# A change to a kernel

A Trainium2 kernel in raw Bass. Each change is traced through the code before it is run; then its result is given, and at the end why.

## The inputs

From the reference program:

~~~python
kernel_name = 'mk_cond_seq_d2_seqx_r2_ed7e4c'
~~~

The reference program's inputs, by name, type and shape:

~~~text
x: float32 [128, 128, 1024]
itok_B_1_2: int32 [128]
L0_cond_W_down: float32 [3, 1024, 512]
L0_cond_b_down: float32 [3, 512]
L0_cond_W_up: float32 [3, 512, 1024]
L0_cond_b_up: float32 [3, 1024]
L0_cond_gamma: float32 [3, 1024]
L0_cond_beta: float32 [3, 1024]
L1_cond_W_down: float32 [3, 1024, 512]
L1_cond_b_down: float32 [3, 512]
L1_cond_W_up: float32 [3, 512, 1024]
L1_cond_b_up: float32 [3, 1024]
L1_cond_ln_w: float32 [3, 1024]
L1_cond_ln_b: float32 [3, 1024]
~~~

## The kernel

This version passes the check below. Parts that the changes do not touch are left out, as marked.

~~~python
import concourse.bass as bass
import numpy as np
from concourse import mybir
from contextlib import ExitStack
NB = 128
H = 1024
K = 512
NP = NB // 2 + 1
NSLOT = 2 * NP
NPH = 2 * NP
XB = 6
M = 6
EPS = 1e-5
class Pair:
    def __init__(self, c, j=None):
        self.c, self.j = c, j
    def __add__(self, d):
        return Pair(self.c + d, self.j)
    def exists(self):
        return self.j is not None or 0 <= self.c < NPH
    def first(self):
        return self.j is None and self.c == 0
    def last(self):
        return self.j is None and self.c == NPH - 1
    def layer(self):
        return int(self.c >= NP)
    def times(self, per, plus=0):
        n = per * self.c + plus
        return n if self.j is None else self.j * (per * M) + n
    def slot(self, e):
        return 2 * (self.c % (XB // 2)) + e
    def lap(self, n):
        k = self.c // n + 1
        return k if self.j is None else self.j * (M // n) + k
def routed_adapters(nc, x, xB, itok, Wd, bd, Wu, bu, ga, be, out):
    fp32 = mybir.dt.float32
    fp32r = mybir.dt.float32r
    i32 = mybir.dt.int32
    ALU = mybir.AluOpType
    ACT = mybir.ActivationFunctionType
    ctx = ExitStack()
    with ctx:
        def sb(name, shape, dt=fp32):
            return ctx.enter_context(nc.sbuf_tensor(name, shape, dt))
        def pb(name, shape):
            return ctx.enter_context(nc.psum_tensor(name, shape, fp32))
        def sem(name):
            return ctx.enter_context(nc.semaphore(name))
# ... lines 49 to 55 left out
        cbd = sb("cbd", [128, K])
        cbu = sb("cbu", [128, H])
# ... lines 58 to 80 left out
        c_first = sb("c_first", [1, 1], i32)
        c_q = sb("c_q", [1, NPH + 2], i32)
        c_new = sb("c_new", [1, NPH + 1], i32)
        c_near = sb("c_near", [1, NPH + 2], i32)
        c_far = sb("c_far", [1, NPH + 2], i32)
        rf, tf, kf, rq = (xt[:, 0, (NB + 1) * n:(NB + 1) * (n + 1)] for n in range(4))
        less, z0, z1 = (xt[:, 1, NB * n:NB * (n + 1)] for n in range(3))
        m0, m1, oneh = (xt[:, 2, NSLOT * n:NSLOT * (n + 1)] for n in range(3))
        pD = [pb("pD0", [128, K]), pb("pD1", [128, K])]
        bX = [pb("bX0", [128, K]), pb("bX1", [128, K])]
        bZ = pb("bZ", [128, K])
# ... lines 92 to 96 left out
        io = xt[:, 5, 0:NSLOT + 1].bitcast(i32)
        htok = nc.dram_tensor("htok", [2, 128, K], fp32).ap()
        mid = nc.dram_tensor("mid", [NSLOT, 128, H], fp32).ap()
        s_it, s_io, s_id, s_p, s_first, s_oh, s_pc, s_ctl, s_far = (sem(n) for n in (
            "s_it", "s_io", "s_id", "s_p", "s_first", "s_oh", "s_pc", "s_ctl", "s_far"))
        s_rd0 = [sem(f"s_rd0{k}") for k in range(4)]
        s_rd = sem("s_rd")
        s_ru = sem("s_ru")
        f_rd = sem("f_rd")
        f_ru = sem("f_ru")
        s_bd = sem("s_bd")
        s_bu = sem("s_bu")
        s_gb = sem("s_gb")
        s_bz = sem("s_bz")
        s_cb = sem("s_cb")
        s_cg = sem("s_cg")
        s_seen = sem("s_seen")
        s_alone = sem("s_alone")
        s_zero = sem("s_zero")
        s_bits = sem("s_bits")
        s_wdh = sem("s_wdh")
        s_wdl = sem("s_wdl")
        s_wd = [sem(f"s_wd{k}") for k in range(2)]
        s_wuh = sem("s_wuh")
        s_wul = sem("s_wul")
        s_wu = [sem(f"s_wu{k}") for k in range(2)]
        s_sub = sem("s_sub")
        s_xq = [sem(f"s_xq{k}") for k in range(2)]
        s_x = [sem(f"s_x{k}") for k in range(XB)]
# ... lines 126 to 129 left out
        s_sd = sem("s_sd")
# ... lines 131 to 152 left out
        def count(eng, s, p, per, plus):
            if p.exists():
                eng.wait_ge(s, p.times(per, plus))
        def steps(eng, body, low, high, ahead, behind):
            for first in (behind, NP + 5):
                for c in range(low, first):
                    body(Pair(c))
                turns = (first // NP * NP + NP - ahead - first) // M
                with eng.Fori(0, turns) as j:
                    for m in range(M):
                        body(Pair(first + m, j))
                low = first + M * turns
            for c in range(low, high):
                body(Pair(c))
        def halves(begin, end):
            def body(i):
                end(i + -1)
                begin(i)
            return body
        def plain_steps(eng, body, low, high):
            for c in range(low, M):
                body(Pair(c))
# ... lines 175 to 180 left out
        def blocks_landed(eng, p, e):
            if p.layer() == 0:
                eng.wait_ge(s_xq[e], p.times(16, 16))
            else:
                eng.wait_ge(s_xq[e], p.times(64, 64 - 48 * NP))
        def turned(eng, p, e):
            eng.wait_ge(s_T, p.times(2, e + 1 - 2 * NP))
        def when(eng, flags, p, do):
            if p.exists() and not p.first():
                with eng.If(eng.value_load(flags[0:1, bass.ds(p.times(1), 1)], min_val=0, max_val=1) == 1):
                    do(p)
        def when_new(eng, p, do):
            if p.first():
                do(p)
            else:
                when(eng, c_new, p, do)
        class Phases:
            def __init__(self, eng, name, begun=0):
                self.eng = eng
                self.reg = eng.alloc_register(name)
                eng.reg_mov(self.reg, begun)
            def next(self):
                before = self.eng.snap(self.reg)
                self.eng.reg_add(self.reg, self.reg, 1)
                return before
        def fetch_down(eng, row, c):
            eng.wait_ge(f_rd, c + 1)
            eng.dma_start(rwd[:, :, :].rearrange("p k n -> p (k n)"), Wd[row, :, :].rearrange("a p n -> (a p) n"))\
               .then_inc(s_rd, 16)
        def fetch_up(eng, row, c):
            eng.wait_ge(f_ru, c + 1)
            eng.dma_start(rwu[:, :, :, :, :].rearrange("p g c n k -> p (g c n k)"),
                          Wu[row, :, :].rearrange("a p n -> (a p) n")).then_inc(s_ru, 16)
# ... lines 214 to 217 left out
        def _(eng):
# ... lines 219 to 221 left out
            def adapter(p):
                return bass.ds(eng.value_load(c_q[0:1, bass.ds(p.times(1), 1)], min_val=0, max_val=5), 1)
# ... lines 224 to 230 left out
            def up_biases(p):
                row = adapter(p)
                count(eng, s_sz, p + -1, 1, 1)
                eng.dma_start(cbu[:, :], bu[row, :].broadcast_to([128, H])).then_inc(s_bu, 16)
# ... lines 235 to 239 left out
            def load_blocks(p, e):
                if not p.exists():
                    return
                if p.layer() == 0:
                    o = item(p, e)
                    count(eng, s_xl, p + -1, 2, e + 1)
                    eng.dma_start(xq[:, e, :, :].rearrange("p b n -> p (b n)"),
                                  xB[bass.ds(o, 1), :, :].rearrange("a p n -> (a p) n")).then_inc(s_xq[e], 16)
                else:
                    o = p.times(2, e - 2 * NP)
                    if (p + -1).layer() == 0:
                        count(eng, s_xl, p + -1, 2, e + 1)
                    else:
                        turned(eng, p + -1, e)
                    for a in range(4):
                        eng.dma_start(xq[32 * a:32 * a + 32, e, :, :],
                                      mid[bass.ds(o, 1), :, 256 * a:256 * a + 256]
                                      .rearrange("a (b j) n -> (a j) b n", j=32)).then_inc(s_xq[e], 16)
            def load_rows(p, e):
                if p.exists():
                    k = p.slot(e)
                    o = item(p, e) if p.layer() == 0 else p.times(2, e - 2 * NP)
                    if (p + -3).exists():
                        eng.wait_ge(s_st[k], (p + -3).lap(3) * 16)
                    eng.dma_start(xt[:, k, :], (x if p.layer() == 0 else mid)[bass.ds(o, 1), :, :]
                                  .rearrange("a p n -> (a p) n")).then_inc(s_x[k], 16)
# ... lines 266 to 277 left out
            def store(p, e):
                if p.last():
                    store_last(p, e)
                elif p.exists():
                    k = p.slot(e)
                    o = p.times(2, e) if p.layer() == 0 else item(p, e)
                    if p.layer() == 1 and e == 1:
                        eng.wait_ge(s_st[p.slot(0)], p.lap(3) * 16)
                        eng.sem_inc(s_alone, 1)
                    count(eng, s_o, p, 2, e + 1)
                    eng.dma_start((mid if p.layer() == 0 else out)[bass.ds(o, 1), :, :].rearrange("a p n -> (a p) n"),
                                  xt[:, k, :]).then_inc(s_st[k], 16)
            def store_h(p, e):
                if p.exists():
                    if (p + -1).exists():
                        eng.wait_ge(s_hq[e], (p + -1).times(64, 64))
                        eng.sem_inc(s_alone, 1)
                    count(eng, s_hg, p, 2, e + 1)
                    eng.dma_start(htok[e, :, :], hg[:, e, :]).then_inc(s_hs[e], 16)
            def load_h(p, e):
                if p.exists():
                    count(eng, s_H, p + -1, 2, e + 1)
                    eng.sem_inc(s_alone, 1)
                    eng.wait_ge(s_hs[e], p.times(16, 16))
                    for a in range(4):
                        eng.dma_start(hq[32 * a:32 * a + 32, e, :, :],
                                      htok[e, :, 128 * a:128 * a + 128].rearrange("(b j) n -> j b n", j=32))\
                           .then_inc(s_hq[e], 16)
            eng.wait_ge(s_first, 1)
            row = bass.ds(eng.value_load(c_first[0:1, 0:1], min_val=0, max_val=2), 1)
            eng.dma_start(cbd[:, :], bd[row, :].broadcast_to([128, K])).then_inc(s_bd, 16)
            eng.wait_ge(f_rd, 1)
            for q in range(4):
                eng.dma_start(rwd[:, 2 * q:2 * q + 2, :].rearrange("p k n -> p (k n)"),
                              Wd[row, :, 2 * K * q:2 * K * q + 2 * K].rearrange("a p n -> (a p) n")).then_inc(s_rd0[q], 16)
            eng.wait_ge(s_ctl, 1)
            def step(i):
                u, v, w, z = i + -3, i + -1, i + -2, i + -4
                load_h(v, 0)
                store_h(v, 1)
                load_blocks(i + 1, 1)
                load_h(v, 1)
                if not (i + 1).first():
                    when_new(eng, i + 1, down_bias)
                load_rows(w, 0)
                load_rows(w, 1)
                store(z, 0)
                store_h(i, 0)
                load_blocks(i + 2, 0)
                store(z, 1)
                when_new(eng, u, gains)
                if i.first():
                    up_biases(i)
                if not v.first():
                    when_new(eng, v, up_biases)
            steps(eng, step, -1, NPH + 4, 2, 6)
            for k in range(4):
                p = Pair(NPH - 3 + k // 2)
                eng.wait_ge(s_st[p.slot(k % 2)], p.lap(3) * 16)
# ... lines 337 to 339 left out
        def _(eng):
            eng.iota(io[:, 0:NSLOT], pattern=[[1, NSLOT]], base=0, channel_multiplier=0).then_inc(s_io, 1)
            eng.iota(io[:, NSLOT:NSLOT + 1], pattern=[[1, 1]], base=0, channel_multiplier=1).then_inc(s_io, 1)
            eng.memset(mhalf[:, :], -0.5).then_inc(s_id, 1)
            eng.memset(rooth[:, :], float(H) ** 0.5).then_inc(s_id, 1)
            eng.memset(zero[:, :], 0.0).then_inc(s_zero, 1)
            eng.wait_ge(s_id, 2)
            eng.wait_ge(s_ctl, 1)
            pg = Phases(eng, "pl_gb")
            def take_gb(p):
                eng.wait_ge(s_gb, pg.next() * 32 + 32)
                eng.sem_inc(s_seen, 1)
            def norm(p):
# ... lines 353 to 360 left out
            def norm_last(p, e):
                n = 2 * (p.c % 2) + e
                count(eng, s_var, p, 1, e + 1)
                eng.tensor_tensor(rstd[:, n:n + 1], var[:, n:n + 1], mhalf[:, 0:1], ALU.pow).then_inc(s_rs, 1)
                count(eng, s_rs, p, 2, 2 * e + 1)
                eng.tensor_tensor(rstd[:, n:n + 1], rstd[:, n:n + 1], rooth[:, 0:1], ALU.mult).then_inc(s_rs, 1)
            def shift(p, e):
                if p.exists():
                    k = p.slot(e)
                    count(eng, s_z, p, 2, e + 1)
                    eng.tensor_tensor(xt[:, k, :], xt[:, k, :], cgb[:, 1, :], ALU.add).then_inc(s_o, 1)
            def sums(p):
                if p.exists():
                    a1, a2 = hT[:, 0, 0:256], hT[:, 0, 256:512]
                    b1, b2 = hT[:, 1, 0:256], hT[:, 1, 256:512]
                    count(eng, s_hl, p + -1, 4, 3)
                    count(eng, s_H, p, 2, 2)
                    eng.tensor_tensor(cs[:, 0, :], b1, b2, ALU.add).then_inc(s_S, 1)
                    count(eng, s_S, p, 4, 1)
                    eng.tensor_tensor(cs[:, 1, :], cs[:, 0, :], a1, ALU.subtract).then_inc(s_S, 1)
                    eng.tensor_tensor(cs[:, 2, :], a1, b1, ALU.subtract).then_inc(s_S, 1)
                    count(eng, s_S, p, 4, 2)
                    eng.tensor_tensor(cs[:, 3, :], a2, cs[:, 1, :], ALU.subtract).then_inc(s_S, 1)
            def step(i):
                w, z = i + -2, i + -4
                sums(w)
                if z.exists():
                    when_new(eng, z, take_gb)
                    eng.sem_inc(s_cg, 1)
                if z.last():
                    norm_last(z, 0)
                    norm_last(z, 1)
                else:
                    norm(z)
                    shift(z, 0)
                    shift(z, 1)
            plain_steps(eng, step, 0, NPH + 4)
        @block.tensor
        def _(eng):
            eng.wait_ge(s_zero, 1)
            for bank in pD:
                last = eng.matmul(bank[:, :], zero[:, 0:128], zero[:, 0:K], start=True, stop=True)
            last.then_inc(s_bits, 1)
            eng.wait_ge(s_oh, 2)
            eng.matmul(pC[0:1, 0:NSLOT], jf[:, :], oneh[:, :], start=True, stop=True)
            eng.matmul(pC[0:1, NSLOT:2 * NSLOT], rf[:, NB:NB + 1], oneh[:, :], start=False, stop=True,
                       skip_group_check=True).then_inc(s_pc, 1)
            for bank in bX + [bZ]:
                last = eng.matmul(bank[:, :], zero[:, 0:128], zero[:, 0:K], start=True, stop=True)
            last.then_inc(s_bits, 1)
            def down(i, e, q):
                if i.exists():
# ... lines 413 to 421 left out
                    if e == 1:
                        last.then_inc(s_Db, 1)
                    elif q == 3:
                        last.then_inc(s_Da, 1)
            def product(u, n, left, bank, start=False):
                if u.exists():
                    count(eng, s_wu[n // 4], u, 1, 1)
                    for c in range(2):
                        for m, (a, w) in enumerate(((hh, wuh), (hh, wul), (hl, wuh))):
                            last = eng.matmul(bank[:, :], a[:, left, 128 * c:128 * c + 128], w[:, n, c, :],
                                              start=(start and c == 0 and m == 0), stop=(c == 1 and m == 2),
                                              skip_group_check=True)
                    last.then_inc(s_P, 1)
            def step(i):
                u = i + -3
                X = bX[u.c % 2]
                count(eng, s_hl, u, 4, 1)
                count(eng, s_sx, u, 1, 1)
                product(u, 0, 0, X)
                down(i, 0, 0)
                count(eng, s_hl, u, 4, 2)
                count(eng, s_sz, u, 1, 1)
                product(u, 1, 1, bZ)
                down(i, 0, 1)
                count(eng, s_v, u, 7, 1)
                product(u, 2, 2, X)
                down(i, 0, 2)
                count(eng, s_hl, u, 4, 3)
                count(eng, s_v, u, 7, 2)
                product(u, 3, 4, bZ)
                down(i, 0, 3)
                count(eng, s_v, u, 7, 3)
                product(u, 4, 3, X)
                down(i, 1, 0)
                count(eng, s_hl, u, 4, 4)
                count(eng, s_v, u, 7, 4)
                product(u, 5, 5, bZ, True)
                down(i, 1, 1)
                count(eng, s_v, u, 7, 5)
                product(u, 6, 6, X)
                down(i, 1, 2)
                down(i, 1, 3)
            plain_steps(eng, step, 0, NPH + 3)
        @block.scalar
        def _(eng):
            eng.wait_ge(s_id, 2)
            eng.activation(gelu_set[:, :], mhalf[:, :], ACT.Gelu)
            eng.wait_ge(s_ctl, 1)
            eng.wait_ge(s_far, 1)
            fd = Phases(eng, "ac_fd", 1)
            fu = Phases(eng, "ac_fu", 1)
            pd = [Phases(eng, f"ac_pd{g}") for g in range(2)]
            pg = [Phases(eng, f"ac_pu{g}") for g in range(2)]
            def adapter(p):
                return bass.ds(eng.value_load(c_q[0:1, bass.ds(p.times(1), 1)], min_val=0, max_val=5), 1)
            def load_down(p):
                fetch_down(eng, adapter(p), fd.next())
            def load_up(p):
                fetch_up(eng, adapter(p), fu.next())
            def high_wd(p, c, q):
                count(eng, s_Db, p + -1, 4, q + 1)
                if p.first():
                    eng.wait_ge(s_rd0[q], 16)
                else:
                    eng.wait_ge(s_rd, c * 16)
                eng.activation(wdh[:, 2 * q:2 * q + 2, :], rwd[:, 2 * q:2 * q + 2, :], ACT.Copy).then_inc(s_wdh, 1)
            def take_wd_0(p):
                c = pd[0].next()
                high_wd(p, c, 0)
                high_wd(p, c, 1)
                eng.wait_ge(s_bd, c * 16 + 16)
                eng.sem_inc(s_seen, 1)
            def take_wd_1(p):
                c = pd[1].next()
                high_wd(p, c, 2)
                high_wd(p, c, 3)
            def high_wu(n, block):
                eng.activation(wuh[:, n, :, :], block, ACT.Copy).then_inc(s_wuh, 1)
            def take_wu_0(p):
                c = pg[0].next()
                count(eng, s_P, p + -1, 7, 4)
                eng.wait_ge(s_ru, c * 16 + 16)
                high_wu(0, b11)
                eng.wait_ge(s_sub, c * 4 + 1)
                high_wu(1, b12)
                eng.wait_ge(s_sub, c * 4 + 2)
                high_wu(2, t2)
                high_wu(3, b22)
            def take_wu_2(p):
                c = pg[1].next()
                eng.wait_ge(s_sub, c * 4 + 4)
                count(eng, s_P, p + -1, 7, 7)
                high_wu(4, b11)
                high_wu(5, b21)
                high_wu(6, t4)
            def high_x(p, e):
                if p.exists():
                    if p.layer() == 0:
                        blocks_landed(eng, p, e)
                        src = xq[:, e, :, :].rearrange("p b n -> p (b n)")
                    else:
                        turned(eng, p, e)
                        src = xT[:, :]
                    if e == 0:
                        count(eng, s_Da, p + -1, 1, 1)
                    else:
                        count(eng, s_Db, p + -1, 4, 4)
                    eng.activation(xh[:, e, :], src, ACT.Copy).then_inc(s_xh, 1)
            def gelu(p, e):
                if p.exists():
                    if e == 0:
                        count(eng, s_Da, p, 1, 1)
                    else:
                        count(eng, s_Db, p, 4, 4)
                    if (p + -1).exists():
                        eng.wait_ge(s_hs[e], (p + -1).times(16, 16))
                    eng.activation(hg[:, e, :], pD[e][:, :], ACT.Gelu).then_inc(s_hg, 1)
            def seed_d(p, e):
                if p.exists():
                    if p.first():
                        eng.wait_ge(s_bits, 1)
                    count(eng, s_hg, p + -1, 2, e + 1)
                    eng.activation(pD[e][:, :], cbd[:, :], ACT.Copy).then_inc(s_sd, 1)
            def seed_x(p):
                if p.exists():
                    if p.first():
                        eng.wait_ge(s_bits, 2)
                    count(eng, s_cb, p, 1, 1)
                    count(eng, s_v, p + -2, 7, 7)
                    eng.activation(bX[p.c % 2][:, :], cbu[:, 0:K], ACT.Copy).then_inc(s_sx, 1)
            def seed_z(p):
                if p.exists():
                    if p.first():
                        eng.wait_ge(s_bits, 2)
                    count(eng, s_cb, p, 1, 1)
                    count(eng, s_v, p + -1, 7, 6)
                    eng.activation(bZ[:, :], cbu[:, K:H], ACT.Copy).then_inc(s_sz, 1)
            def high_h(w, g):
                u = w + -1
                if w.exists():
                    count(eng, s_P, u, 7, 2 * g + 1)
                    if g == 0:
                        count(eng, s_H, w, 2, 1)
                        dst, src = hh[:, 0, :], hT[:, 0, 0:256]
                    elif g == 3:
                        count(eng, s_H, w, 2, 2)
                        dst, src = hh[:, 5:7, :], hT[:, :, 256:512]
                    else:
                        count(eng, s_S, w, 4, 2 * g)
                        dst, src = hh[:, 2 * g - 1:2 * g + 1, :], cs[:, 2 * g - 2:2 * g, :]
                    eng.activation(dst, src, ACT.Copy).then_inc(s_hh, 1)
            def square(u, e, m):
                if u.exists():
                    b = u.c % 2
                    n = 2 * b + e
                    k = 2 * e + m
                    if m == 0:
                        count(eng, s_nm, u, 2, e + 1)
                    count(eng, s_sq, u, 4, k)
                    eng.activation(junk[:, :], xt[:, u.slot(e), K * m:K * m + K], ACT.Square, bias=nmean[:, n:n + 1],
                                   accum_out=ssq[:, b, m, e:e + 1]).then_inc(s_sq, 1)
            def normal(p, e):
                if p.exists() and not p.last():
                    n, k = 2 * (p.c % 2) + e, p.slot(e)
                    count(eng, s_rs, p, 2, 2)
                    count(eng, s_n, p, 2, e + 1)
                    eng.activation(xt[:, k, :], xt[:, k, :], ACT.Copy, scale=rstd[:, n:n + 1]).then_inc(s_z, 1)
            def begin(i):
                when_new(eng, i, take_wd_1)
                high_x(i, 1)
                gelu(i + -1, 1)
                seed_d(i, 1)
                high_h(i + -2, 0)
                if i.first():
                    fetch_up(eng, adapter(i), 0)
                when_new(eng, i + -3, take_wu_2)
                if i.j is None and i.c == 2:
                    take_wu_0(Pair(0))
                when(eng, c_near, i + -2, load_up)
                when(eng, c_far, i, load_up)
                when(eng, c_near, i + 1, load_down)
                when(eng, c_far, i + 2, load_down)
            def end(i):
                u, w = i + -3, i + -2
                high_h(w, 1)
                normal(u + -1, 0)
                high_x(i + 1, 0)
                gelu(i, 0)
                high_h(w, 2)
                when(eng, c_new, w, take_wu_0)
                when_new(eng, i + 1, take_wd_0)
                seed_d(i + 1, 0)
                normal(u + -1, 1)
                seed_x(w)
                seed_z(w)
                square(u, 0, 0)
                square(u, 0, 1)
                high_h(w, 3)
                square(u, 1, 0)
                square(u, 1, 1)
            steps(eng, halves(begin, end), -1, NPH + 5, 0, 5)
        @block.vector
        def _(eng):
            chain = [0]
            def link(ins):
                chain[0] += 1
                ins.then_inc(s_p, 1)
                eng.wait_ge(s_p, chain[0])
            n0, n1, par0, par1, own, pos, edge = (ct[:, n:n + 1] for n in range(7))
            eng.sem_inc(f_rd, 1)
            eng.sem_inc(f_ru, 1)
            eng.wait_ge(s_it, 32)
            eng.wait_ge(s_io, 2)
            eng.tensor_copy(jf[:, :], io[:, NSLOT:NSLOT + 1]).then_inc(s_oh, 1)
            link(eng.tensor_scalar(tf[:, :], it[:, :], 0.0, 3.0, ALU.is_lt, ALU.mult))
            link(eng.tensor_tensor(tf[:, :], tf[:, :], it[:, :], ALU.add))
            link(eng.tensor_scalar(rf[:, :], tf[:, :], 0.0, 2.0, ALU.max, ALU.min))
            eng.tensor_copy(c_first[:, :], rf[0:1, 0:1]).then_inc(s_first, 1)
            link(eng.tensor_scalar(rq[:, :], rf[:, :], rf[:, 0:1], None, ALU.subtract))
            link(eng.tensor_scalar(tf[:, :], rq[:, :], 0.0, 3.0, ALU.is_lt, ALU.mult))
# ... lines 642 to 657 left out
            link(eng.tensor_copy(ct[:, 2:4], ci[:, :]))
            eng.tensor_scalar(m0[:, :], io[:, 0:NSLOT], n0, par0, ALU.is_ge, ALU.mult).then_inc(s_p, 1)
            chain[0] += 1
            link(eng.tensor_scalar(edge, n1, n0, par0, ALU.add, ALU.add))
            eng.tensor_tensor(m0[:, :], io[:, 0:NSLOT], m0[:, :], ALU.subtract).then_inc(s_p, 1)
            chain[0] += 1
            link(eng.tensor_scalar(m1[:, :], io[:, 0:NSLOT], edge, par1, ALU.is_ge, ALU.mult))
            link(eng.tensor_tensor(m0[:, :], m0[:, :], m1[:, :], ALU.subtract))
            eng.tensor_scalar(oneh[:, :], m0[:, :], float(NB - 1), pos, ALU.min, ALU.is_equal).then_inc(s_oh, 1)
            eng.wait_ge(s_pc, 1)
            heads = pC[0:1, NSLOT:2 * NSLOT].rearrange("p (n two) -> p n two", two=2)[:, :, 0]
            eng.tensor_copy(c_ord[:, :], pC[0:1, 0:NSLOT])
# ... lines 670 to 672 left out
            link(eng.tensor_scalar(c_q[:, NP:NPH], heads, 3.0, None, ALU.add))
            eng.tensor_tensor(c_new[:, 1:NPH], c_q[:, 1:NPH], c_q[:, 0:NPH - 1], ALU.not_equal).then_inc(s_ctl, 1)
            eng.wait_ge(s_ctl, 1)
            eng.memset(c_near[:, 0:1], 0)
            eng.memset(c_near[:, NPH:NPH + 2], 0)
            eng.memset(c_far[:, NPH:NPH + 2], 0)
            eng.tensor_tensor(c_near[:, 1:2], c_new[:, 1:2], c_new[:, 0:1], ALU.min)
            link(eng.tensor_tensor(c_near[:, 2:NPH], c_new[:, 1:NPH - 1], c_new[:, 0:NPH - 2], ALU.max))
            link(eng.tensor_tensor(c_near[:, 2:NPH], c_near[:, 2:NPH], c_new[:, 2:NPH], ALU.min))
            eng.tensor_tensor(c_far[:, 0:NPH], c_new[:, 0:NPH], c_near[:, 0:NPH], ALU.subtract).then_inc(s_far, 1)
            eng.wait_ge(s_far, 1)
            pd = [Phases(eng, f"ve_pd{g}") for g in range(2)]
            pt = Phases(eng, "ve_pt")
            pg = [Phases(eng, f"ve_pu{g}") for g in range(2)]
            def low_wd(c, q):
                eng.wait_ge(s_wdh, c * 4 + (q + 1))
                s = slice(2 * q, 2 * q + 2)
                eng.tensor_tensor(wdl[:, s, :], rwd[:, s, :], wdh[:, s, :].bitcast(fp32), ALU.subtract)\
                   .then_inc(s_wdl, 1)
            def take_wd_0(p):
                c = pd[0].next()
                low_wd(c, 0)
                low_wd(c, 1)
                eng.wait_ge(s_wdl, c * 4 + 2)
                eng.sem_inc(s_seen, 1)
            def take_wd_1(p):
                c = pd[1].next()
                low_wd(c, 2)
                low_wd(c, 3)
                eng.wait_ge(s_wdl, c * 4 + 4)
                eng.sem_inc(f_rd, 1)
            def low_wu(c, n, block):
                eng.wait_ge(s_wuh, c + (n + 1))
                eng.tensor_tensor(wul[:, n, :, :], block, wuh[:, n, :, :].bitcast(fp32), ALU.subtract)\
                   .then_inc(s_wul, 1)
            def factors(p):
                c = pt.next()
                eng.wait_ge(s_ru, c * 16 + 16)
                eng.tensor_tensor(b12, b12, b11, ALU.subtract).then_inc(s_sub, 1)
                eng.wait_ge(s_sub, c * 4 + 1)
                eng.tensor_tensor(t2, b22, b12, ALU.subtract).then_inc(s_sub, 1)
                eng.wait_ge(s_sub, c * 4 + 2)
                eng.tensor_tensor(t4, b21, t2, ALU.subtract).then_inc(s_sub, 1)
            def take_wu_0(p):
                c = pg[0].next()
                eng.wait_ge(s_bu, c * 16 + 16)
                eng.tensor_tensor(cbu[:, K:H], cbu[:, K:H], cbu[:, 0:K], ALU.subtract).then_inc(s_bz, 1)
                low_wu(c * 7, 0, b11)
                low_wu(c * 7, 1, b12)
                low_wu(c * 7, 2, t2)
                low_wu(c * 7, 3, b22)
                eng.wait_ge(s_wul, c * 7 + 1)
                eng.tensor_tensor(b11, t2, b11, ALU.subtract).then_inc(s_sub, 1)
                eng.wait_ge(s_wul, c * 7 + 4)
                eng.sem_inc(s_seen, 1)
                eng.wait_ge(s_bz, c + 1)
                eng.sem_inc(s_seen, 1)
            def take_wu_2(p):
                c = pg[1].next()
                low_wu(c * 7, 4, b11)
                low_wu(c * 7, 5, b21)
                low_wu(c * 7, 6, t4)
                eng.wait_ge(s_wul, c * 7 + 7)
                eng.sem_inc(f_ru, 1)
            def ready(p, s):
                if p.exists():
                    eng.sem_inc(s, 1)
            def transpose_x(p, e):
                if p.exists() and p.layer() == 1:
                    blocks_landed(eng, p, e)
                    if e == 0:
                        count(eng, s_xl, p + -1, 2, 2)
                    else:
                        count(eng, s_xl, p, 2, 1)
                    eng.transpose(xT[:, :].rearrange("p (k b j) -> p k b j", b=4, j=32),
                                  xq[:, e, :, :].rearrange("p b (k i) -> p k b i", i=32)).then_inc(s_T, 1)
            def low_x(p, e):
                if p.exists():
                    src = xT[:, :] if p.layer() == 1 else xq[:, e, :, :].rearrange("p b n -> p (b n)")
                    count(eng, s_xh, p, 2, e + 1)
                    eng.tensor_tensor(xl[:, e, :], src, xh[:, e, :].bitcast(fp32), ALU.subtract).then_inc(s_xl, 1)
            def transpose_h(p, e):
                if p.exists():
                    eng.wait_ge(s_hq[e], p.times(64, 64))
                    count(eng, s_S, p + -1, 4, 4)
                    count(eng, s_hl, p + -1, 4, 4)
                    eng.transpose(hT[:, e, :].rearrange("p (k b j) -> p k b j", b=4, j=32),
                                  hq[:, e, :, :].rearrange("p b (k i) -> p k b i", i=32)).then_inc(s_H, 1)
            def low_h(w, g):
                if w.exists():
                    if g == 0:
                        blocks, src = hl[:, 0, :], hT[:, 0, 0:256]
                        high = hh[:, 0, :]
                    elif g == 3:
                        blocks, src, high = hl[:, 5:7, :], hT[:, :, 256:512], hh[:, 5:7, :]
                    else:
                        n = 2 * g - 1
                        blocks, high = hl[:, n:n + 2, :], hh[:, n:n + 2, :]
                        src = cs[:, n - 1:n + 1, :]
                    count(eng, s_hh, w, 4, g + 1)
                    eng.tensor_tensor(blocks, src, high.bitcast(fp32), ALU.subtract).then_inc(s_hl, 1)
            def half(u, e, n):
                return xt[:, u.slot(e), K * n:K * n + K]
            def onto(u, n, bank, e, m):
                if u.exists():
                    if n < 3:
                        eng.wait_ge(s_x[u.slot(e)], u.lap(3) * 16)
                    count(eng, s_P, u, 7, n)
                    eng.tensor_tensor(half(u, e, m), bank[:, :], half(u, e, m), ALU.add).then_inc(s_v, 1)
            def last_onto(u, n, bank, e, m, after):
                if u.exists():
                    b = u.c % 2
                    if after is not None:
                        count(eng, s_v, u, 7, after)
                    count(eng, s_P, u, 7, n)
                    eng.scalar_tensor_tensor(out=half(u, e, m), in0=bank[:, :], scalar=1.0, in1=half(u, e, m),
                                             op0=ALU.mult, op1=ALU.add,
                                             accum_out=ys[:, b, 2 * e + m:2 * e + m + 1]).then_inc(s_v, 1)
            def mean(u, e, n):
                if u.exists():
                    b = u.c % 2
                    count(eng, s_v, u, 7, n)
                    eng.tensor_scalar(nmean[:, 2 * b + e:2 * b + e + 1], ys[:, b, 2 * e:2 * e + 1],
                                      ys[:, b, 2 * e + 1:2 * e + 2], -1.0 / H, ALU.add, ALU.mult).then_inc(s_nm, 1)
            def variance(u):
                if u.exists():
                    b = u.c % 2
                    count(eng, s_sq, u, 4, 4)
                    eng.scalar_tensor_tensor(out=var[:, 2 * b:2 * b + 2], in0=ssq[:, b, 0, :], scalar=H * EPS,
                                             in1=ssq[:, b, 1, :], op0=ALU.add, op1=ALU.add).then_inc(s_var, 1)
            def scale(u, e):
                if u.exists():
                    n, k = 2 * (u.c % 2) + e, u.slot(e)
                    count(eng, s_sq, u, 4, 2 * e + 2)
                    count(eng, s_cg, u, 1, 1)
                    eng.scalar_tensor_tensor(out=xt[:, k, :], in0=xt[:, k, :], scalar=nmean[:, n:n + 1],
                                             in1=cgb[:, 0, :], op0=ALU.add, op1=ALU.mult).then_inc(s_n, 1)
# ... lines 810 to 814 left out
            def finish(u, e):
                n, k = 2 * (u.c % 2) + e, u.slot(e)
                count(eng, s_n, u, 2, e + 1)
                count(eng, s_rs, u, 2, 2 * e + 2)
                for m in range(2):
                    h = slice(K * m, K * m + K)
                    eng.scalar_tensor_tensor(out=xt[:, k, h], in0=xt[:, k, h], scalar=rstd[:, n:n + 1],
                                             in1=cgb[:, 1, h], op0=ALU.mult, op1=ALU.add).then_inc(s_f, 1)
            def last_rows(u):
                variance_last(u, 0)
                scale(u, 0)
                variance_last(u, 1)
                finish(u, 0)
                scale(u, 1)
                finish(u, 1)
            def begin(i):
                u, w = i + -3, i + -2
                transpose_h(w, 0)
                transpose_h(w, 1)
                when_new(eng, i, take_wd_1)
                ready(i, s_wd[1])
                onto(u, 1, bX[u.c % 2], 0, 0)
                low_x(i, 1)
                onto(u, 2, bZ, 1, 1)
                low_h(w, 0)
                if i.j is None and i.c == 2:
                    take_wu_0(Pair(0))
            def end(i):
                u, w = i + -3, i + -2
                X = bX[u.c % 2]
                if (u + -1).last():
                    last_rows(u + -1)
                    return
                if u.last():
                    variance(u + -1)
                onto(u, 3, X, 0, 1)
                when_new(eng, u, take_wu_2)
                ready(u, s_wu[1])
                when(eng, c_near, w, factors)
                if not u.last():
                    variance(u + -1)
                scale(u + -1, 0)
                scale(u + -1, 1)
                low_h(w, 1)
                last_onto(u, 4, bZ, 0, 1, 3)
                transpose_x(i + 1, 0)
                last_onto(u, 5, X, 1, 1, 2)
                low_x(i + 1, 0)
                last_onto(u, 6, bZ, 0, 0, 1)
                mean(u, 0, 6)
                when(eng, c_new, w, take_wu_0)
                ready(w, s_cb)
                ready(w, s_wu[0])
                transpose_x(i + 1, 1)
                when(eng, c_far, i + -1, factors)
                when_new(eng, i + 1, take_wd_0)
                ready(i + 1, s_wd[0])
                low_h(w, 2)
                last_onto(u, 7, X, 1, 0, None)
                mean(u, 1, 7)
                low_h(w, 3)
                if i.j is None and i.c == 1:
                    factors(Pair(0))
            steps(eng, halves(begin, end), -1, NPH + 5, 0, 5)
_OUT = ((NB, 128, H), "float32")
def kernel(x, itok_B_1_2, L0_cond_W_down, L0_cond_b_down, L0_cond_W_up, L0_cond_b_up, L0_cond_gamma, L0_cond_beta,
           L1_cond_W_down, L1_cond_b_down, L1_cond_W_up, L1_cond_b_up, L1_cond_ln_w, L1_cond_ln_b):
# ... lines 882 to 898 left out
    for name, a in given.items():
        a = np.ascontiguousarray(a)
        arrays[f"in_{name}"] = a
        args.append(nc.dram_tensor(f"in_{name}", a.shape, mybir.dt.from_np(a.dtype), kind="ExternalInput").ap())
    out = nc.dram_tensor("out_0", _OUT[0], mybir.dt.from_np(np.dtype(_OUT[1])), kind="ExternalOutput").ap()
# ... lines 904 to 907 left out
~~~

## The check

Each version is built for the chip and then run in the instruction-level simulator with its race detector on. The run must end, and the outputs must be finite and agree with the reference within bounds. A version can fail by a data race, a semaphore race, a deadlock, NaN or inf, wrong values, a read of memory that it has not written, or a refusal by the build. The simulator fills memory that was never written with NaN and refuses most reads of bytes that still belong to an earlier tile.

## Change 1, to the kernel above

~~~diff
--- before.py
+++ after.py
@@ -81,8 +81,8 @@
         c_first = sb("c_first", [1, 1], i32)
         c_q = sb("c_q", [1, NPH + 2], i32)
         c_new = sb("c_new", [1, NPH + 1], i32)
-        c_near = sb("c_near", [1, NPH + 2], i32)
-        c_far = sb("c_far", [1, NPH + 2], i32)
+        c_near = sb("c_near", [1, NPH], i32)
+        c_kind = sb("c_kind", [1, NPH + 2], i32)
         rf, tf, kf, rq = (xt[:, 0, (NB + 1) * n:(NB + 1) * (n + 1)] for n in range(4))
         less, z0, z1 = (xt[:, 1, NB * n:NB * (n + 1)] for n in range(3))
         m0, m1, oneh = (xt[:, 2, NSLOT * n:NSLOT * (n + 1)] for n in range(3))
@@ -97,8 +97,8 @@
         io = xt[:, 5, 0:NSLOT + 1].bitcast(i32)
         htok = nc.dram_tensor("htok", [2, 128, K], fp32).ap()
         mid = nc.dram_tensor("mid", [NSLOT, 128, H], fp32).ap()
-        s_it, s_io, s_id, s_p, s_first, s_oh, s_pc, s_ctl, s_far = (sem(n) for n in (
-            "s_it", "s_io", "s_id", "s_p", "s_first", "s_oh", "s_pc", "s_ctl", "s_far"))
+        s_it, s_io, s_id, s_p, s_first, s_oh, s_pc, s_ctl, s_kind = (sem(n) for n in (
+            "s_it", "s_io", "s_id", "s_p", "s_first", "s_oh", "s_pc", "s_ctl", "s_kind"))
         s_rd0 = [sem(f"s_rd0{k}") for k in range(4)]
         s_rd = sem("s_rd")
         s_ru = sem("s_ru")
@@ -119,7 +119,7 @@
         s_wd = [sem(f"s_wd{k}") for k in range(2)]
         s_wuh = sem("s_wuh")
         s_wul = sem("s_wul")
-        s_wu = [sem(f"s_wu{k}") for k in range(2)]
+        s_wu = [sem(f"s_wu{k}") for k in range(3)]
         s_sub = sem("s_sub")
         s_xq = [sem(f"s_xq{k}") for k in range(2)]
         s_x = [sem(f"s_x{k}") for k in range(XB)]
@@ -153,8 +153,8 @@
         def count(eng, s, p, per, plus):
             if p.exists():
                 eng.wait_ge(s, p.times(per, plus))
-        def steps(eng, body, low, high, ahead, behind):
-            for first in (behind, NP + 5):
+        def steps(eng, body, low, high, ahead, behind, back):
+            for first in (behind, NP + back):
                 for c in range(low, first):
                     body(Pair(c))
                 turns = (first // NP * NP + NP - ahead - first) // M
@@ -185,15 +185,27 @@
                 eng.wait_ge(s_xq[e], p.times(64, 64 - 48 * NP))
         def turned(eng, p, e):
             eng.wait_ge(s_T, p.times(2, e + 1 - 2 * NP))
-        def when(eng, flags, p, do):
-            if p.exists() and not p.first():
-                with eng.If(eng.value_load(flags[0:1, bass.ds(p.times(1), 1)], min_val=0, max_val=1) == 1):
+        class Kinds:
+            def __init__(self, eng, name):
+                self.eng = eng
+                self.regs = [eng.alloc_register(f"{name}{k}") for k in range(M)]
+            def read(self, p):
+                if p.exists():
+                    self.eng.reg_load(self.regs[p.c % M], c_kind[0:1, bass.ds(p.times(1), 1)])
+            def when_far(self, p, do):
+                if p.exists() and not p.first():
+                    with self.eng.If(self.eng.snap(self.regs[p.c % M]) == 1):
+                        do(p)
+            def when_near(self, p, do):
+                if p.exists() and not p.first():
+                    with self.eng.If(self.eng.snap(self.regs[p.c % M]) == 2):
+                        do(p)
+            def when_new(self, p, do):
+                if p.first():
                     do(p)
-        def when_new(eng, p, do):
-            if p.first():
-                do(p)
-            else:
-                when(eng, c_new, p, do)
+                elif p.exists():
+                    with self.eng.If(self.eng.snap(self.regs[p.c % M]) >= 1):
+                        do(p)
         class Phases:
             def __init__(self, eng, name, begun=0):
                 self.eng = eng
@@ -311,26 +323,29 @@
                 eng.dma_start(rwd[:, 2 * q:2 * q + 2, :].rearrange("p k n -> p (k n)"),
                               Wd[row, :, 2 * K * q:2 * K * q + 2 * K].rearrange("a p n -> (a p) n")).then_inc(s_rd0[q], 16)
             eng.wait_ge(s_ctl, 1)
+            eng.wait_ge(s_kind, 1)
+            kinds = Kinds(eng, "sp_kind")
             def step(i):
                 u, v, w, z = i + -3, i + -1, i + -2, i + -4
+                kinds.read(i + 1)
                 load_h(v, 0)
                 store_h(v, 1)
                 load_blocks(i + 1, 1)
                 load_h(v, 1)
                 if not (i + 1).first():
-                    when_new(eng, i + 1, down_bias)
+                    kinds.when_new(i + 1, down_bias)
                 load_rows(w, 0)
                 load_rows(w, 1)
                 store(z, 0)
                 store_h(i, 0)
                 load_blocks(i + 2, 0)
                 store(z, 1)
-                when_new(eng, u, gains)
+                kinds.when_new(u, gains)
                 if i.first():
                     up_biases(i)
                 if not v.first():
-                    when_new(eng, v, up_biases)
-            steps(eng, step, -1, NPH + 4, 2, 6)
+                    kinds.when_new(v, up_biases)
+            steps(eng, step, -1, NPH + 4, 2, 6, 5)
             for k in range(4):
                 p = Pair(NPH - 3 + k // 2)
                 eng.wait_ge(s_st[p.slot(k % 2)], p.lap(3) * 16)
@@ -345,7 +360,9 @@
             eng.memset(zero[:, :], 0.0).then_inc(s_zero, 1)
             eng.wait_ge(s_id, 2)
             eng.wait_ge(s_ctl, 1)
+            eng.wait_ge(s_kind, 1)
             pg = Phases(eng, "pl_gb")
+            kinds = Kinds(eng, "pl_kind")
             def take_gb(p):
                 eng.wait_ge(s_gb, pg.next() * 32 + 32)
                 eng.sem_inc(s_seen, 1)
@@ -385,7 +402,8 @@
                 w, z = i + -2, i + -4
                 sums(w)
                 if z.exists():
-                    when_new(eng, z, take_gb)
+                    kinds.read(z)
+                    kinds.when_new(z, take_gb)
                     eng.sem_inc(s_cg, 1)
                 if z.last():
                     norm_last(z, 0)
@@ -425,7 +443,7 @@
                         last.then_inc(s_Da, 1)
             def product(u, n, left, bank, start=False):
                 if u.exists():
-                    count(eng, s_wu[n // 4], u, 1, 1)
+                    count(eng, s_wu[min(n // 2, 2)], u, 1, 1)
                     for c in range(2):
                         for m, (a, w) in enumerate(((hh, wuh), (hh, wul), (hl, wuh))):
                             last = eng.matmul(bank[:, :], a[:, left, 128 * c:128 * c + 128], w[:, n, c, :],
@@ -467,10 +485,12 @@
             eng.wait_ge(s_id, 2)
             eng.activation(gelu_set[:, :], mhalf[:, :], ACT.Gelu)
             eng.wait_ge(s_ctl, 1)
-            eng.wait_ge(s_far, 1)
+            eng.wait_ge(s_kind, 1)
+            kinds = Kinds(eng, "ac_kind")
             fd = Phases(eng, "ac_fd", 1)
             fu = Phases(eng, "ac_fu", 1)
             pd = [Phases(eng, f"ac_pd{g}") for g in range(2)]
+            pb = Phases(eng, "ac_pb")
             pg = [Phases(eng, f"ac_pu{g}") for g in range(2)]
             def adapter(p):
                 return bass.ds(eng.value_load(c_q[0:1, bass.ds(p.times(1), 1)], min_val=0, max_val=5), 1)
@@ -478,6 +498,9 @@
                 fetch_down(eng, adapter(p), fd.next())
             def load_up(p):
                 fetch_up(eng, adapter(p), fu.next())
+            def bias_landed(p):
+                eng.wait_ge(s_bd, pb.next() * 16 + 16)
+                eng.sem_inc(s_seen, 1)
             def high_wd(p, c, q):
                 count(eng, s_Db, p + -1, 4, q + 1)
                 if p.first():
@@ -489,8 +512,6 @@
                 c = pd[0].next()
                 high_wd(p, c, 0)
                 high_wd(p, c, 1)
-                eng.wait_ge(s_bd, c * 16 + 16)
-                eng.sem_inc(s_seen, 1)
             def take_wd_1(p):
                 c = pd[1].next()
                 high_wd(p, c, 2)
@@ -587,39 +608,42 @@
                     count(eng, s_n, p, 2, e + 1)
                     eng.activation(xt[:, k, :], xt[:, k, :], ACT.Copy, scale=rstd[:, n:n + 1]).then_inc(s_z, 1)
             def begin(i):
-                when_new(eng, i, take_wd_1)
+                kinds.read(i + 2)
+                kinds.when_new(i, take_wd_1)
                 high_x(i, 1)
                 gelu(i + -1, 1)
                 seed_d(i, 1)
                 high_h(i + -2, 0)
                 if i.first():
                     fetch_up(eng, adapter(i), 0)
-                when_new(eng, i + -3, take_wu_2)
+                kinds.when_new(i + -3, take_wu_2)
                 if i.j is None and i.c == 2:
                     take_wu_0(Pair(0))
-                when(eng, c_near, i + -2, load_up)
-                when(eng, c_far, i, load_up)
-                when(eng, c_near, i + 1, load_down)
-                when(eng, c_far, i + 2, load_down)
             def end(i):
                 u, w = i + -3, i + -2
+                kinds.when_near(w, load_up)
+                kinds.when_far(i, load_up)
+                kinds.when_near(i + 1, load_down)
+                kinds.when_far(i + 2, load_down)
                 high_h(w, 1)
                 normal(u + -1, 0)
                 high_x(i + 1, 0)
                 gelu(i, 0)
                 high_h(w, 2)
-                when(eng, c_new, w, take_wu_0)
-                when_new(eng, i + 1, take_wd_0)
+                if not w.first():
+                    kinds.when_new(w, take_wu_0)
+                kinds.when_new(i + 1, bias_landed)
                 seed_d(i + 1, 0)
                 normal(u + -1, 1)
                 seed_x(w)
                 seed_z(w)
+                kinds.when_new(i + 1, take_wd_0)
                 square(u, 0, 0)
                 square(u, 0, 1)
                 high_h(w, 3)
                 square(u, 1, 0)
                 square(u, 1, 1)
-            steps(eng, halves(begin, end), -1, NPH + 5, 0, 5)
+            steps(eng, halves(begin, end), -1, NPH + 5, 0, 5, 5)
         @block.vector
         def _(eng):
             chain = [0]
@@ -674,16 +698,17 @@
             eng.tensor_tensor(c_new[:, 1:NPH], c_q[:, 1:NPH], c_q[:, 0:NPH - 1], ALU.not_equal).then_inc(s_ctl, 1)
             eng.wait_ge(s_ctl, 1)
             eng.memset(c_near[:, 0:1], 0)
-            eng.memset(c_near[:, NPH:NPH + 2], 0)
-            eng.memset(c_far[:, NPH:NPH + 2], 0)
+            eng.memset(c_kind[:, NPH:NPH + 2], 0)
             eng.tensor_tensor(c_near[:, 1:2], c_new[:, 1:2], c_new[:, 0:1], ALU.min)
             link(eng.tensor_tensor(c_near[:, 2:NPH], c_new[:, 1:NPH - 1], c_new[:, 0:NPH - 2], ALU.max))
             link(eng.tensor_tensor(c_near[:, 2:NPH], c_near[:, 2:NPH], c_new[:, 2:NPH], ALU.min))
-            eng.tensor_tensor(c_far[:, 0:NPH], c_new[:, 0:NPH], c_near[:, 0:NPH], ALU.subtract).then_inc(s_far, 1)
-            eng.wait_ge(s_far, 1)
+            eng.tensor_tensor(c_kind[:, 0:NPH], c_new[:, 0:NPH], c_near[:, 0:NPH], ALU.add).then_inc(s_kind, 1)
+            eng.wait_ge(s_kind, 1)
+            kinds = Kinds(eng, "ve_kind")
             pd = [Phases(eng, f"ve_pd{g}") for g in range(2)]
             pt = Phases(eng, "ve_pt")
-            pg = [Phases(eng, f"ve_pu{g}") for g in range(2)]
+            pb = Phases(eng, "ve_pb")
+            pg = [Phases(eng, f"ve_pu{g}") for g in range(3)]
             def low_wd(c, q):
                 eng.wait_ge(s_wdh, c * 4 + (q + 1))
                 s = slice(2 * q, 2 * q + 2)
@@ -713,22 +738,28 @@
                 eng.tensor_tensor(t2, b22, b12, ALU.subtract).then_inc(s_sub, 1)
                 eng.wait_ge(s_sub, c * 4 + 2)
                 eng.tensor_tensor(t4, b21, t2, ALU.subtract).then_inc(s_sub, 1)
+            def bias(p):
+                c = pb.next()
+                eng.wait_ge(s_bu, c * 16 + 16)
+                eng.tensor_tensor(cbu[:, K:H], cbu[:, K:H], cbu[:, 0:K], ALU.subtract).then_inc(s_bz, 1)
+                eng.wait_ge(s_bz, c + 1)
+                eng.sem_inc(s_seen, 1)
             def take_wu_0(p):
                 c = pg[0].next()
-                eng.wait_ge(s_bu, c * 16 + 16)
-                eng.tensor_tensor(cbu[:, K:H], cbu[:, K:H], cbu[:, 0:K], ALU.subtract).then_inc(s_bz, 1)
                 low_wu(c * 7, 0, b11)
                 low_wu(c * 7, 1, b12)
+                eng.wait_ge(s_wul, c * 7 + 2)
+                eng.sem_inc(s_seen, 1)
+            def take_wu_1(p):
+                c = pg[1].next()
                 low_wu(c * 7, 2, t2)
                 low_wu(c * 7, 3, b22)
                 eng.wait_ge(s_wul, c * 7 + 1)
                 eng.tensor_tensor(b11, t2, b11, ALU.subtract).then_inc(s_sub, 1)
                 eng.wait_ge(s_wul, c * 7 + 4)
                 eng.sem_inc(s_seen, 1)
-                eng.wait_ge(s_bz, c + 1)
-                eng.sem_inc(s_seen, 1)
             def take_wu_2(p):
-                c = pg[1].next()
+                c = pg[2].next()
                 low_wu(c * 7, 4, b11)
                 low_wu(c * 7, 5, b21)
                 low_wu(c * 7, 6, t4)
@@ -829,53 +860,57 @@
                 finish(u, 1)
             def begin(i):
                 u, w = i + -3, i + -2
-                transpose_h(w, 0)
-                transpose_h(w, 1)
-                when_new(eng, i, take_wd_1)
-                ready(i, s_wd[1])
-                onto(u, 1, bX[u.c % 2], 0, 0)
-                low_x(i, 1)
-                onto(u, 2, bZ, 1, 1)
-                low_h(w, 0)
-                if i.j is None and i.c == 2:
-                    take_wu_0(Pair(0))
-            def end(i):
-                u, w = i + -3, i + -2
                 X = bX[u.c % 2]
                 if (u + -1).last():
                     last_rows(u + -1)
                     return
+                kinds.read(i + 1)
+                transpose_h(w, 0)
+                transpose_h(w, 1)
+                onto(u, 1, X, 0, 0)
+                kinds.when_new(i, take_wd_1)
+                ready(i, s_wd[1])
+                low_x(i, 1)
+                onto(u, 2, bZ, 1, 1)
+                low_h(w, 0)
                 if u.last():
                     variance(u + -1)
                 onto(u, 3, X, 0, 1)
-                when_new(eng, u, take_wu_2)
-                ready(u, s_wu[1])
-                when(eng, c_near, w, factors)
+                kinds.when_new(u, take_wu_2)
+                ready(u, s_wu[2])
+                kinds.when_near(w, factors)
                 if not u.last():
                     variance(u + -1)
                 scale(u + -1, 0)
                 scale(u + -1, 1)
-                low_h(w, 1)
                 last_onto(u, 4, bZ, 0, 1, 3)
                 transpose_x(i + 1, 0)
                 last_onto(u, 5, X, 1, 1, 2)
+                kinds.when_new(w, bias)
+                ready(w, s_cb)
                 low_x(i + 1, 0)
                 last_onto(u, 6, bZ, 0, 0, 1)
                 mean(u, 0, 6)
-                when(eng, c_new, w, take_wu_0)
-                ready(w, s_cb)
+            def end(i):
+                u, w = i + -3, i + -2
+                if (u + -1).last():
+                    return
+                low_h(w, 1)
+                transpose_x(i + 1, 1)
+                kinds.when_new(w, take_wu_0)
                 ready(w, s_wu[0])
-                transpose_x(i + 1, 1)
-                when(eng, c_far, i + -1, factors)
-                when_new(eng, i + 1, take_wd_0)
+                low_h(w, 2)
+                last_onto(u, 7, bX[u.c % 2], 1, 0, None)
+                mean(u, 1, 7)
+                kinds.when_far(i + -1, factors)
+                kinds.when_new(w, take_wu_1)
+                ready(w, s_wu[1])
+                kinds.when_new(i + 1, take_wd_0)
                 ready(i + 1, s_wd[0])
-                low_h(w, 2)
-                last_onto(u, 7, X, 1, 0, None)
-                mean(u, 1, 7)
                 low_h(w, 3)
                 if i.j is None and i.c == 1:
                     factors(Pair(0))
-            steps(eng, halves(begin, end), -1, NPH + 5, 0, 5)
+            steps(eng, halves(begin, end), -1, NPH + 5, 1, 4, 4)
 _OUT = ((NB, 128, H), "float32")
 def kernel(x, itok_B_1_2, L0_cond_W_down, L0_cond_b_down, L0_cond_W_up, L0_cond_b_up, L0_cond_gamma, L0_cond_beta,
            L1_cond_W_down, L1_cond_b_down, L1_cond_W_up, L1_cond_b_up, L1_cond_ln_w, L1_cond_ln_b):
~~~

### Trace

1. The hunks, in order.
- `c_near` shrinks to `[1, NPH]`; `c_far` becomes `c_kind` `[1, NPH + 2]`; `s_far` becomes `s_kind`; `s_wu` grows from 2 to 3.
- `steps` gains `back`. `Kinds` holds six registers per engine, filled by `reg_load` from `c_kind`.
- SP and Pool use `Kinds` and wait on `s_kind`.
- PE `product` indexes `s_wu[min(n // 2, 2)]`.
- ACT: `bias_landed` split from `take_wd_0`; fetches move from the end of `begin` to the start of `end`; `take_wd_0` moves after `seed_z`.
- DVE: `c_kind` = new + near; `bias` and `take_wu_1` are split out; `begin`/`end` are re-cut; steps use ahead 1, behind 4, back 4.

2. Flag values. `c_near` is new and (one of the two previous new), so `c_new + c_near` gives 0 none, 1 far, 2 near. The tests `== 1`, `== 2`, `>= 1` match. `c_near[0:1]`, `[1:2]` and `[2:NPH]` are all written, so the smaller tensor covers every use. `c_new[0]` is set, if at all, in left-out lines 670 to 672; the old code read it too.

3. Is every tested register loaded? ACT loads pair i+2 at `begin(i)`: pair 1 at begin(-1), pair 2 at begin(0). end(-1) tests far(1), end(0) tests far(2). Pair 0 is never loaded, but `first()` handles it in all three methods. DVE and SP load i+1 from i = -1, pair 0 included; Pool loads z directly before its test.

4. Is a register overwritten while live? ACT `read(i + 2)` replaces pair i-4; the oldest later use is i-3 in `take_wu_2`. DVE and SP replace i-5, with oldest use u = i-3. Loops step by M = 6, so `p.c % M` is consistent across trips. Each use goes through `snap`, after the `reg_load`.

5. Bounds. ACT's second loop starts at 70 and runs (130-0-70)//6 = 10 trips, so i reaches 129 and `read` takes index 131, as `exists()` is true with j. `c_kind` has 132 entries and `memset(c_kind[:, NPH:NPH + 2], 0)` wrote 130 and 131. `link` waits and then the `s_kind` increment follow that memset on DVE, and all four readers wait `s_kind >= 1`.

6. DVE loop limits. first = 4: (65-1-4)//6 = 10 trips, i = 4..63; begin(63) uses i+1 = 64, still layer 0. Trip one runs end(3), with u = 0, then begin(4), with u-1 = 0: nothing there needs `first()`. Unrolled 64..68. first = 69: (130-1-69)//6 = 10 trips, i = 69..128; begin(128) touches 129 only through `read`, `transpose_x`, `low_x`, none of which ask `last()`. end(68) uses layer-1 u = 65. Unrolled 129..134: begin(132) has `u.last()`, end(132) does `last_onto(129, 7)` and its mean, begin(133) runs `last_rows(129)`, end(133) returns. Nothing is lost or doubled.

7. `s_wu` split. Products 0,1 use index 0, products 2,3 index 1, products 4 to 6 index 2. `take_wu_0` waits `s_wul` 7c+2 before `ready(w, s_wu[0])`; `take_wu_1` waits 7c+4 before index 1; `take_wu_2` 7c+7 before index 2. Each `low_wu` waited `s_wuh`, so the high parts are written as well. The overwrite of `wuh`/`wul` 0 to 3 is held by ACT's `count(eng, s_P, p + -1, 7, 4)`.

8. `s_sub` order: can far factors of pair w+1 slip before `take_wu_1(w)` and take its fourth count? In `end(i)` far(i-1) precedes it in the code, but far(w+1) requires w not new, so both cannot run at one step. Near factors(w) come in begin(i), after `take_wu_1(u)` in end(i-1) and `take_wu_2(u)`. The sequence 4c+1..4c+4 holds.

9. Pair 0. ACT still runs `take_wu_0(Pair(0))` in begin(2) and is barred in end(2) by `if not w.first()`. DVE `factors(Pair(0))` in end(1) gives `s_sub` 3 beforehand; DVE's `take_wu_0` and `take_wu_1` follow in end(2) through `when_new`'s first branch. ACT begin(3) waits `s_sub` 4, supplied in end(2).

10. Does near factors in DVE begin(i) hang against the fetch now in ACT end(i)? ACT needs only begin(i): `s_Db` of i-1, `s_H` of w, `s_P` of u's product 0, and `s_sub` of u. DVE has already passed transposes, onto 1, `take_wd_1`, `low_x`, `low_h(w,0)` and `take_wu_2`. The fetch is the first thing in end(i), and its `f_ru` was raised by `take_wu_2`. For near(i+1) load_down, `f_rd` comes from `take_wd_1(i)`, earlier in begin(i). Both close.

11. `bias(w)` in begin(i) waits `s_bu`. SP issued it in step(i-1), after `s_sz` of pair i-3, which ACT gives in end(i-1). That `seed_z` needs `s_v` 6 of pair i-4, from begin(i-1). No dependence returns to begin(i). `bias` waits `s_bz` before `ready(w, s_cb)`, so `seed_x`/`seed_z` read finished `cbu`; the DMA overwrite waits for `s_sz`.

12. `bias_landed(i+1)` precedes `seed_d(i+1, 0)`, and its counter advances once per new adapter. The body of `down_bias` is left out. `seed_d(i+1, 1)` follows in ACT order.

13. ACT `take_wd_0(i+1)` after `seed_z(w)`: `seed_z` needs `s_cb` and `s_v(u)` 6, both from begin(i). `s_v` 6 needs product 5, which needs `low_h(u,3)` (end(i-1)), `s_v` 4 and `s_wu[2]`. None needs the new down weights. DVE's `take_wd_0` comes after the other work of end(i).

14. DVE order. onto counts are still 1..7 in sequence. `transpose_x(i+1,1)` follows `low_x(i+1,0)` and waits `s_xl`, so `xT` is free; SP's load of those blocks in step(i) needs `turned(i,1)` from end(i-1), or `low_x(i,1)`. `low_h(w,1)` later than before: `s_hl` still counts g = 0,1,2,3; Pool's next `sums` and PE's next product read it afterwards. ACT does not need it for `high_h(w,2)`, which waits `s_P(u)` 5 and `s_S`.

15. PSUM banks. `seed_x(w)` waits `s_v` 7 of w-2, given in end(i-1); `seed_z` waits `s_v` 6 of u; product 5 with start=True waits `s_v` 4. The reader of each bank is finished before the next writer.

16. Names: local `pb = Phases(...)` shadows the PSUM helper only inside engine functions that do not call it. Register totals cannot be formed; the Trainium skill does not say how many there are.

17. Weighed: no fault found. The riskiest new access is DVE's early `bias(w)` on `cbu`, closed by `eng.wait_ge(s_bu, c * 16 + 16)` together with SP's `count(eng, s_sz, p + -1, 1, 1)`. The remaining doubt is register use and the left-out bodies. The forecast is a pass.

Verdict before the run: it passes the check (chance of passing: 85 in 100).

### Result

The version passed the check. It also gave the right result on a Trainium2 chip.

## Why change 1 passed

A near version failed with a data race:

~~~text
RaceCondition: Single-core race (core 0)
READ(cbd) without proper synchronization with prior op WRITE(cbd) that updates s_bd to 16, but this READ only waited on s_bd >= 0. The prior op is SDMA packets on HWDGE queue of SP (qSPDynamicHW) engines 0,1,2,3,4,5,6,7,8,9,10,11,12,13,14,15 (#3 on engine 0).
Prior Instruction I-69 :  SP DMACopy out=[dt.float32@cbd_set:[[512, 128], [1, 512]], R64[SP_bcreg0_lo:SP_bcreg0_hi]] in=[dt.float32@in_bd_set:R[SP_tmp_67][[0, 128], [1, 512]], R64[SP_bcreg0_lo:SP_bcreg0_hi]] queue=qSPDynamicHW mode=Copy oob_is_err=True cce_op=AluOpType.bypass single_packet=False ant_dge_precooked=True  update:S[s_bd]+=16
[cut]
~~~

From that version to this one:

~~~diff
--- before.py
+++ after.py
@@ -154,6 +154,6 @@
             if p.exists():
                 eng.wait_ge(s, p.times(per, plus))
-        def steps(eng, body, low, high, ahead, behind):
-            for first in (behind, NP + 5):
+        def steps(eng, body, low, high, ahead, behind, back):
+            for first in (behind, NP + back):
                 for c in range(low, first):
                     body(Pair(c))
@@ -346,5 +346,5 @@
                 if not v.first():
                     kinds.when_new(v, up_biases)
-            steps(eng, step, -1, NPH + 4, 2, 6)
+            steps(eng, step, -1, NPH + 4, 2, 6, 5)
             for k in range(4):
                 p = Pair(NPH - 3 + k // 2)
@@ -491,4 +491,5 @@
             fu = Phases(eng, "ac_fu", 1)
             pd = [Phases(eng, f"ac_pd{g}") for g in range(2)]
+            pb = Phases(eng, "ac_pb")
             pg = [Phases(eng, f"ac_pu{g}") for g in range(2)]
             def adapter(p):
@@ -498,4 +499,7 @@
             def load_up(p):
                 fetch_up(eng, adapter(p), fu.next())
+            def bias_landed(p):
+                eng.wait_ge(s_bd, pb.next() * 16 + 16)
+                eng.sem_inc(s_seen, 1)
             def high_wd(p, c, q):
                 count(eng, s_Db, p + -1, 4, q + 1)
@@ -629,4 +633,5 @@
                 if not w.first():
                     kinds.when_new(w, take_wu_0)
+                kinds.when_new(i + 1, bias_landed)
                 seed_d(i + 1, 0)
                 normal(u + -1, 1)
@@ -639,5 +644,5 @@
                 square(u, 1, 0)
                 square(u, 1, 1)
-            steps(eng, halves(begin, end), -1, NPH + 5, 0, 5)
+            steps(eng, halves(begin, end), -1, NPH + 5, 0, 5, 5)
         @block.vector
         def _(eng):
@@ -906,5 +911,5 @@
                 if i.j is None and i.c == 1:
                     factors(Pair(0))
-            steps(eng, halves(begin, end), -1, NPH + 5, 0, 5)
+            steps(eng, halves(begin, end), -1, NPH + 5, 1, 4, 4)
 _OUT = ((NB, 128, H), "float32")
 def kernel(x, itok_B_1_2, L0_cond_W_down, L0_cond_b_down, L0_cond_W_up, L0_cond_b_up, L0_cond_gamma, L0_cond_beta,
~~~

The riskiest place is ACT's read of `cbd`. Before the change, `take_wd_0` ran ahead of `seed_d(i + 1, 0)` and held `eng.wait_ge(s_bd, c * 16 + 16)`. The change moves `take_wd_0` behind `seed_z(w)` and removes that wait from it, so `seed_d` needs another guard.

That guard is `kinds.when_new(i + 1, bias_landed)`, placed directly before `seed_d(i + 1, 0)`. For pair 0, `when_new` takes its `first()` branch in `end(-1)`, and `pb.next() * 16 + 16` gives 16, the full count of SP's first `cbd` DMA. `seed_d` for e = 1 follows on the same engine. Later adapters advance `pb` by one each; the body of `down_bias`, which would load them, is left out.

The near version lacks `pb`, `bias_landed` and the call. Its message says the read of `cbd` "only waited on s_bd >= 0" after I-69, SP's DMA that raises `s_bd` to 16. The reader is cut off; likely it is `seed_d` of pair 0.

The rule is that a read of bytes written by an SP DMA must follow a wait that shows the DMA complete, as a wait for its full increment does. The message shows the checker enforcing it, and the Trainium skill's DMA page says only the full 16 means all data landed. The near version on a chip: not run.

The trace in hindsight. The forecast was right. Step 12 decided it: `bias_landed(i+1)` precedes `seed_d(i+1, 0)` and its counter advances once per new adapter. It did not spell out that the moved `take_wd_0` had held the only printed `s_bd` wait.

Step 13 is false in "DVE's take_wd_0 comes after the other work of end(i)": `low_h(w, 3)` follows it, and at `i.c == 1` so does `factors(Pair(0))`. Its point that `seed_z` does not need the new down weights stands. Step 10's list of what ACT's `begin(i)` needs is incomplete: `high_x` also waits `s_xq` or `s_T`, `gelu` waits `s_hs`, and `take_wu_2` waits `s_P` 7 of pair i-4. These come from earlier steps, so its conclusion stands.

Step 2 rested on left-out lines for `c_new[0]`, step 12 on `down_bias`. The pass settles step 16's register doubt for this build, and shows no failure from those unseen lines on the tested input.

To carry over. When a block that carries a DMA wait is moved behind a read or loses that wait, list every reader the wait protected and check that each still follows a wait for the full increment, starting with the first trip.
